# A change to a kernel

A Trainium2 kernel in raw Bass. Each change is traced through the code before it is run; then its result is given, and at the end why.

## The inputs

The reference program's inputs, by name, type and shape:

~~~text
L0_attn_u: float32 [4, 1024, 256]
L0_attn_Wq: float32 [256, 256]
L0_attn_bq: float32 [256]
L0_attn_Wk: float32 [256, 256]
L0_attn_bk: float32 [256]
L0_attn_Wv: float32 [256, 256]
L0_attn_bv: float32 [256]
L0_attn_ssm_k_kernel: float32 [256, 512]
L0_attn_ssm_k_D: float32 [256]
L0_attn_ssm_kernel: float32 [32, 512]
L0_attn_D: float32 [32]
L0_attn_Wo: float32 [256, 256]
L0_attn_bo: float32 [256]
L0_ffn_Wr: float32 [256, 8]
L0_ffn_W1: float32 [8, 256, 1024]
L0_ffn_W2: float32 [8, 1024, 256]
L0_c: float32 [4, 256]
L0_wmod: float32 [256, 1536]
~~~

## The kernel

This version passes the check below. Parts that the changes do not touch are left out, as marked.

~~~python
from contextlib import ExitStack, contextmanager
import numpy as np
import concourse.bass as bass
from concourse import mybir
ALU = mybir.AluOpType
ACT = mybir.ActivationFunctionType
AX = mybir.AxisListType
F32 = mybir.dt.float32
I32 = mybir.dt.int32
U32 = mybir.dt.uint32
F32R = mybir.dt.float32r
P = 128
B, L, D = 4, 1024, 256
TB = L // P
TILES = B * TB
DC = D // P
NJ = 8
HEADS = D // NJ
TAPS = 512
HALF = TAPS
FREQS = 2 * HALF
JT = FREQS // P
JR = JT // 2
JP = JT // 2
CT = HALF // P
BY_PARITY = (*range(0, CT, 2), *range(1, CT, 2))
OFFS = TAPS // P + 1
TOEP = OFFS * P
PAD = P + TAPS + P
E, F, TOPK = 8, 1024, 2
TOKENS = B * L
CAP = -(-TOKENS * TOPK * 5 // (4 * E))
SLOTS = E * CAP
FC = F // P
GROUP = 256
GT = GROUP // P
GROUPS = CAP // GROUP
PAIRS = (E - 2) // 2
FIRST, PAIR, LAST = range(GROUPS), range(GROUPS, 3 * GROUPS), range(GROUPS, 2 * GROUPS)
PIECE = 512
PIECES = 2 * DC * F // PIECE
PASSES = ((0, 0), (0, 1), (1, 0))
ROUNDS = 5
BITS = 30
LOGIT_BANK = (6, 6, 4, 5)
MODS = 6
SA, CA, GA, SB, CB, GB = range(MODS)
EPS = 1e-5
BANK = 512
ARENA = 27648
SPLIT = 184
def constants():
    block, parity, sample = np.meshgrid(np.arange(CT // 2), np.arange(2), np.arange(P), indexing="ij")
    t = (block * 2 * P + sample * 2 + parity).reshape(HALF, 1)
    m = np.arange(HALF // 2)[None, :]
    angle = 2 * np.pi * ((2 * m + 1) * t % (4 * HALF)) / (4 * HALF)
# ... lines 57 to 60 left out
    return {
        "dft": forward,
        "idft": np.ascontiguousarray(forward.T),
        "ident": np.eye(P, dtype=np.float32),
        "sign": np.stack([1.0 - 2.0 * (p % 2), 2.0 * (p % 2) - 1.0], 1).astype(np.float32),
        "group_ones": same.astype(np.float32),
        "group_before": (same & (p[:, None] < p[None, :])).astype(np.float32),
        "digit_int": np.tile(np.append(4 ** np.arange(BITS // 2 - 1, -1, -1)[:, None] * np.arange(1, 4), [0, 0, 0]).astype(np.int32), (P, 1)),
        "digit_unit": np.tile((4.0 ** np.arange(BITS // 2 - 1, -1, -1)).astype(np.float32), (P, 1)),
        "expert_id": np.tile(np.arange(E, dtype=np.float32), (P, 1)),
# ... lines 71 to 73 left out
class Chain:
    def __init__(self, eng, sem):
        self.eng, self.sem, self.base, self.n = eng, sem, 0, 0
    def link(self, instruction):
        self.n += 1
        instruction.then_inc(self.sem, 1)
        self.eng.wait_ge(self.sem, self.base + self.n)
    @contextmanager
    def loop(self, times, per):
        start = self.base + self.n
        with self.eng.Fori(0, times) as i:
            self.base, self.n = i * per + start, 0
            yield i
            assert self.n == per, (self.n, per)
        self.base, self.n = start + times * per, 0
def adaln_block(nc, u, w_qkv, b_all, k_taps, kD, ssm, sD, w_out, Wr, W1, W2, cT, wmod, K, out):
    with ExitStack() as ctx:
        def sb(name, shape, dt=F32):
            return ctx.enter_context(nc.sbuf_tensor(name, shape, dt))
        def sem(name):
            return ctx.enter_context(nc.semaphore(name))
# ... lines 95 to 97 left out
        ps = ctx.enter_context(nc.psum_tensor("ps", [P, 8, BANK], F32))
        def parts(name, start, shape):
            size = int(np.prod(shape[1:]))
            return parts_at(name, (start, start + size), shape)
        def parts_at(name, starts, shape):
            return [nc.alloc_sbuf_tensor_at(f"{name}_{part}", shape, F32R, offset=arena_at + 4 * start)
                    for start, part in zip(starts, ("high", "low"))]
        def region(start, size):
            return arena[:, start:start + size]
        R1, R2, FT, IT, KK0, WO0, WQ0, MA0, BI0, T0 = (
            0, 4096, 8192, 12288, 16384, 18432, 18944, 20480, 22528, 23552)
        kkT = region(T0, 1024).rearrange("p (c e) -> p c e", c=CT)
        kk_parity = region(T0 + 1024, 2048)
        wmod_sb = [region(start, MODS * D) for start in (FT + 2048, IT + 2048)]
        ssm_pad = region(MA0, PAD)
        mod_row = region(MA0 + PAD, 4 * D)
        kD_row = region(MA0 + PAD + 4 * D, D)
        clamp_a = region(T0 + 3072, D)
        clamp_b = region(T0 + 3328, D)
        x_buf = [region(R1 + 2048 * i, 2048).rearrange("p (t d) -> p t d", t=TB) for i in range(2)]
        h_full = [region(T0 + BANK * i, BANK) for i in range(2)]
        hT_parts = [parts_at(f"hT{i}", (R2 + 2048 * i, (FT, IT)[i] + 2048), [P, DC, L]) for i in range(2)]
        wqkv_parts = [parts_at("wqkv0", (KK0, KK0 + 1536), [P, 3 * D]),
                      parts_at("wqkv1", (KK0 + 768, MA0), [P, 3 * D])]
        wqkvT = region(WQ0, 1536).rearrange("p (c n) -> p c n", c=DC)
        woT = region(WO0, 512).rearrange("p (c n) -> p c n", c=DC)
        bias = region(BI0, 1024)
        dft = region(FT, 2048).rearrange("p (c m) -> p c m", c=CT)
        idft = region(IT, 2048).rearrange("p (j t) -> p j t", j=JP)
        kk_spec = region(KK0, 2048).rearrange("p (j e) -> p j e", j=JT)
        parity_spec = region(WQ0, 4096).rearrange("p (j h e) -> p j h e", j=JT, h=2)
        spec = region(R1, 4096).rearrange("p (j h e) -> p j h e", j=JT, h=2)
        folded_prod = region(R2, 4096).rearrange("p (j h e) -> p j h e", j=JT, h=2)
        tmp = [region(T0 + 2048 * i, 2048).rearrange("p (j h e) -> p j h e", j=JR, h=2) for i in range(2)]
        k_stage = region(FT + 2048, 2048).rearrange("p (c e) -> p c e", c=TB)
        kv_buf = [region(R1 + 2048 * i, 2048).rearrange("p (t i j) -> p t i j", t=TILES, i=NJ) for i in range(2)]
        kv_parts = [parts(f"kv{i}", FT + 4096 * i, [P, 2048]) for i in range(2)]
        toep_raw = [region(WQ0 + TOEP * i, TOEP) for i in range(2)]
        toep_parts = [parts(f"toep{i}", start, [P, TOEP]) for i, start in enumerate((KK0, MA0))]
        qy = [region(T0 + 512 * g, 512).rearrange("p (t i j) -> p t i j", t=2 * B, i=NJ) for g in range(4)]
        zero = region(T0 + 2048, 2048)
        mod_d = region(R2, 4096).rearrange("p (b m d) -> p b m d", b=B, m=4)
        x_again = [region(FT + 2048 * i, 2048).rearrange("p (t d) -> p t d", t=TB) for i in range(2)]
        yT = region(IT, 2048).rearrange("p (c t) -> p c t", c=DC)
        h2T = region(IT + 2048, 2048).rearrange("p (c t) -> p c t", c=DC)
        wo_gated = [region(KK0 + 512 * i, 512).rearrange("p (c n) -> p c n", c=DC) for i in range(2)]
        bo_gated = [region(KK0 + 1024 + 256 * i, 256) for i in range(2)]
        routing = region(MA0, 2048).rearrange("p (a t e) -> p a t e", a=8, t=TILES)
        logits, probs, top_v, top_f, first, second, routed, slot_t = (routing[:, a] for a in range(8))
        gate_l = region(T0, 256)
        is_gt = region(T0 + 256, 256)
        is_eq = region(T0 + 512, 256)
        scan = region(T0 + 768, 256)
        rank = region(T0 + 1024, 256)
        keep = region(T0 + 1280, 256)
        ones_l = region(T0 + 1536, 256)
        junk = [region(T0 + start, 256) for start in (1792, 3072, 3328)]
        picked = region(T0 + 2048, 256).rearrange("p (t e) -> p t e", t=TILES)
        top_i = region(T0 + 2304, 256).bitcast(U32).rearrange("p (t e) -> p t e", t=TILES)
        gate_cols = region(T0 + 2816, 256).rearrange("p (r e b q) -> p r e b q", r=2, e=E, b=B)
        row_max, row_sum, slot_tmp, slot_0, slot_1 = (region(T0 + 2560 + TILES * i, TILES) for i in range(5))
        slot = [slot_0, slot_1]
        w_raw = [qkv[:, 16 * i:16 * i + 16, 0:D] for i in range(2)]
        w1_parts = [parts(f"w1_{i}", start, [P, DC * F]) for i, start in enumerate((R1, IT))]
        w2_parts = [parts(f"w2_{i}", start, [P, FC * D]) for i, start in enumerate((FT, KK0))]
        hid_parts = parts("hidden", 20480, [P, FC * GROUP])
# ... lines 164 to 194 left out
        row_total = sb("row_total", [P, 1])
        before = sb("before", [P, 1])
        weight = [sb(f"weight{r}", [P, TILES]) for r in range(2)]
        to_slot = [sb(f"to_slot{r}", [P, TILES], U32) for r in range(2)]
        from_slot = [sb(f"from_slot{r}", [P, TILES], U32) for r in range(2)]
        mod_dram = nc.dram_tensor("mod_scratch", [B, 4 * D], F32)
        ssm_dram = nc.dram_tensor("ssm_scratch", [HEADS, PAD], F32)
        xe_dram = nc.dram_tensor("xe_scratch", [SLOTS + TOKENS, D], F32)
        ye_dram = nc.dram_tensor("ye_scratch", [SLOTS, D], F32)
        stage_done = [sem(f"stage{k}_done") for k in range(8)]
        chain_v, chain_s, chain_g = sem("vector_chain"), sem("scalar_chain"), sem("gpsimd_chain")
        consts_in, c_in, w_qkv_in, kk_in, kD_in, ssm_in, wmod_in, bias_in, dft_in, idft_in = (
            sem(n) for n in ("consts_in", "c_in", "w_qkv_in", "kk_in", "kD_in", "ssm_in", "wmod_in",
                             "bias_in", "dft_in", "idft_in"))
        eps_set, exp_c, siluT_ready, modT_psum, modT_ready, mod_psum, mod_read, mod_ready, mod_out = (
            sem(n) for n in ("eps_set", "exp_c", "siluT_ready", "modT_psum", "modT_ready", "mod_psum", "mod_read",
                             "mod_ready", "mod_out"))
        ident_in, wo_in = sem("ident_in"), sem("wo_in")
        kkT_ready, kk_spec_psum, ssm_ready, ssm_out = (
            sem(n) for n in ("kkT_ready",
                             "kk_spec_psum", "ssm_ready", "ssm_out"))
        kk_copied, kk_spec_ready = sem("kk_copied"), sem("kk_spec_ready")
        x_in = [sem(f"x_in{i}") for i in range(2)]
        w_qkv_high, w_qkv_low, h_full_ready, hT_low = (
            sem(n) for n in ("w_qkv_high", "w_qkv_low", "h_full_ready", "hT_low"))
        var_ready, std_ready, x_shift_ready, h_ready, hT_psum, hT_high, qkv_psum, qkv_ready = (
            sem(n) for n in ("var_ready", "std_ready", "x_shift_ready", "h_ready", "hT_psum", "hT_high", "qkv_psum",
                             "qkv_ready"))
        spec_psum, spec_ready, parity_used, conv_psum, conv_ready, k_turned = (
            sem(n) for n in ("spec_psum", "spec_ready", "parity_used", "conv_psum", "conv_ready", "k_turned"))
        fold_ready = [sem(f"fold_ready{parity}") for parity in range(2)]
        toep_in = [sem(f"toep_in{i}") for i in range(2)]
        toep_high, toep_low, kv_ready, kv_high, kv_low, mix_psum, mix_read, zero_set, xe_zeroed, mod_d_in = (
            sem(n) for n in ("toep_high", "toep_low", "kv_ready", "kv_high", "kv_low", "mix_psum", "mix_read", "zero_set", "xe_zeroed", "mod_d_in"))
        x_again_in = [sem(f"x_again_in{i}") for i in range(2)]
        wo_ready, x_ready, yT_psum, yT_ready, attn_psum, x2_ready, var2_ready, std2_ready = (
            sem(n) for n in ("wo_ready", "x_ready", "yT_psum", "yT_ready", "attn_psum", "x2_ready",
                             "var2_ready", "std2_ready"))
        shift_ready, norm2_ready, scaled2, h2_ready, h2T_psum, h2T_ready, logit_psum, logit_ready = (
            sem(n) for n in ("shift_ready", "norm2_ready", "scaled2", "h2_ready", "h2T_psum", "h2T_ready",
                             "logit_psum", "logit_ready"))
        centred, exp_done, gate_ready, gateT_psum, count_ready, count_psum, slots_ready, slotT_psum = (
            sem(n) for n in ("centred", "exp_done", "gate_ready", "gateT_psum", "count_ready",
                             "count_psum", "slots_ready", "slotT_psum"))
        rows_out = [sem(f"rows_out{r}") for r in range(2)]
        w_high, w_low, xeT_high, xeT_low, hid_high, hid_low = (
            sem(n) for n in ("w_high", "w_low", "xeT_high", "xeT_low", "hid_high", "hid_low"))
        waited, to_slot_ready = sem("waited"), sem("to_slot_ready")
        w_in = [sem(f"w_in{i}") for i in range(2)]
        xe_in = [sem(f"xe_in{i}") for i in range(2)]
        xeT_psum, hid_psum, ye_psum, ye_ready = (sem(n) for n in ("xeT_psum", "hid_psum", "ye_psum", "ye_ready"))
        ye_out = [sem(f"ye_out{i}") for i in range(2)]
        low_rows_in = [sem(f"low_rows_in{b}") for b in range(B)]
        high_rows_in = [[sem(f"high_rows_in{b}_{half}") for half in range(2)] for b in range(B)]
        weighted, out_ready, out_stored = sem("weighted"), sem("out_ready"), sem("out_stored")
        modT_ps = ps[:, 0, 0:4 * DC * B].rearrange("p (m c b) -> p m c b", m=4, c=DC)
        tile_view = qkv[:, :, :].rearrange("p (t b) n -> p t b n", b=B)
        def rows_of(b, lo, hi):
            return tile_view[:, :, bass.ds(b, 1), lo:hi].rearrange("p t o n -> p t (o n)")
        def mod_of(table, b, m, shape):
            return table[:, bass.ds(b, 1), m, :].to_broadcast(shape)
        ALL = [P, TB, D]
        HALF_ROW = TB // 2
        u_tiles = u.rearrange("b (t p) d -> b p t d", p=P)
        out_tiles = out.rearrange("b (t p) d -> b p t d", p=P)
        def stage_end(eng, k):
            eng.drain().then_inc(stage_done[k], 1)
            eng.wait_ge(stage_done[k], 5)
        def backwards(v):
            last = v[:, v.shape[1] - 1:v.shape[1]]
            return bass.AP(last.tensor, last.offset, [last.ap[0], [-1, v.shape[1]]])
        kv_flat = [region(R1 + 2048 * i, 2048) for i in range(2)]
        def parity_tiles(v, parity):
            return v.rearrange("p (j o) h e -> p o j h e", o=2)[:, parity]
        kk_parity_view = kk_parity.rearrange("p (j h e) -> p j h e", j=JT, h=1)
        kk_view = kk_spec.unsqueeze(2)
        real, imag = slice(0, JR), slice(JR, JT)
        def join_parities(engine, dst, src, part, e):
            even, odd = (parity_tiles(src[:, part, :, e], o) for o in range(2))
            mid = part.start + JR // 2
            engine.tensor_tensor(dst[:, part.start:mid, :, e], even, odd, ALU.add)
            return engine.tensor_tensor(dst[:, mid:part.stop, :, e], even, odd, ALU.subtract)
        def spectral_product(eng, engine, link, b, e, width):
            eng.wait_ge(spec_ready, JT * b + JT + 4)
            join_parities(engine, spec, parity_spec, real, e)
            link(join_parities(engine, spec, parity_spec, imag, e))
            eng.sem_inc(parity_used, 1)
            for i, (to, source) in enumerate(((real, imag), (imag, real))):
                factor = sign[:, 1 - i:2 - i]
                if engine is nc.vector:
                    last = engine.scalar_tensor_tensor(spec[:, to, 1, e], spec[:, source, 0, e], factor, spec[:, to, 1, e],
                                                       ALU.mult, ALU.add)
                else:
                    last = engine.tensor_scalar(tmp[i][:, :, 0, e], spec[:, source, 0, e], factor, None, ALU.mult)
            link(last)
            if engine is nc.gpsimd:
                for i, to in enumerate((real, imag)):
                    last = engine.tensor_tensor(spec[:, to, 1, e], spec[:, to, 1, e], tmp[i][:, :, 0, e], ALU.add)
                link(last)
            shape = [P, JR, 2, width]
            k_re, k_im = (kk_view[:, part, :, e].to_broadcast(shape) for part in (real, imag))
            s_re, s_im, t0, t1 = spec[:, real, :, e], spec[:, imag, :, e], tmp[0][:, :, :, e], tmp[1][:, :, :, e]
            engine.tensor_tensor(t0, k_re, s_re, ALU.mult)
            link(engine.tensor_tensor(t1, k_im, s_im, ALU.mult))
            link(engine.tensor_tensor(t0, t0, t1, ALU.subtract))
            engine.tensor_tensor(t1, k_re, s_im, ALU.mult)
            link(engine.tensor_tensor(s_re, k_im, s_re, ALU.mult))
            link(engine.tensor_tensor(s_im, t1, s_re, ALU.add))
            for parity, op in enumerate((ALU.add, ALU.subtract)):
                if b >= 1:
                    eng.wait_ge(conv_psum, CT * (b - 1) + (parity + 1) * CT // 2)
                for part, v in enumerate((t0, s_im)):
                    j = parity * JP + part * JP // 2
                    last = engine.tensor_tensor(folded_prod[:, j:j + JP // 2, :, e], v[:, 0:JP // 2], v[:, JP // 2:JP], op)
                link(last)
                eng.sem_inc(fold_ready[parity], 1)
        def w_piece(q, part, piece):
            table = (w1_parts if piece < PIECES // 2 else w2_parts)[q][part]
            start = PIECE * (piece % (PIECES // 2))
            return table[:, start:start + PIECE].rearrange("p (s f) -> p s f", f=D)
        def raw_piece(q, piece):
            return w_raw[q][:, 2 * piece:2 * piece + 2]
        block = ctx.enter_context(nc.Block())
        @block.sync
        def _(sp):
            sp.dma_start(c_sb[:], cT.rearrange("(c p) b -> p c b", p=P)).then_inc(c_in, 16)
            for dc in range(DC):
                sp.dma_start(wmod_sb[dc], wmod[dc * P:(dc + 1) * P, :]).then_inc(wmod_in, 16)
            sp.dma_start(x_buf[0], u_tiles[0]).then_inc(x_in[0], 16)
            sp.dma_start(ident[:], K["ident"]).then_inc(ident_in, 16)
            sp.dma_start(kkT.rearrange("p (c o) e -> p c (o e)", o=2),
                         k_taps.rearrange("(c p o) e -> p c (o e)", p=P, o=2)).then_inc(kk_in, 16)
            sp.dma_start(dft, K["dft"].rearrange("(c p) m -> p c m", p=P)).then_inc(dft_in, 16)
            sp.dma_start(x_buf[1], u_tiles[1]).then_inc(x_in[1], 16)
            sp.dma_start(wqkvT, w_qkv.rearrange("(c p) n -> p c n", p=P)).then_inc(w_qkv_in, 16)
            sp.dma_start(bias, b_all.to_broadcast([P, 4 * D])).then_inc(bias_in, 16)
            sp.wait_ge(ssm_ready, 2)
            sp.dma_start(ssm_dram[:, :], ssm_pad[0:HEADS, :]).then_inc(ssm_out, 16)
            sp.dma_start(idft, K["idft"].rearrange("(j p) t -> p j t", p=P)).then_inc(idft_in, 16)
            for dst, name in ((sign, "sign"), (group_ones, "group_ones"),
                              (group_before, "group_before"), (digit_int, "digit_int"),
                              (digit_unit, "digit_unit"), (expert_id, "expert_id"),
                              (slot_base, "slot_base"), (trash_slot, "trash_slot")):
                sp.dma_start(dst[:], K[name]).then_inc(consts_in, 16)
            sp.dma_start(wr_sb[:], Wr.rearrange("(c p) e -> p c e", p=P)).then_inc(consts_in, 16)
            for b in range(2, B):
# ... lines 341 to 349 left out
            def load_toeplitz(h):
                shifted = bass.AP(ssm_dram, h * PAD, [[1, P], [1, TOEP]])
                sp.dma_start(toep_raw[h % 2], shifted).then_inc(toep_in[h % 2], 16)
            with sp.Fori(0, B) as b:
                for parity in range(2):
                    sp.wait_ge(conv_ready, CT * b + CT + (parity + 1) * CT // 2)
                    for half in range(2):
                        dst = tile_view[parity::2, half::2, bass.ds(b, 1), 2 * D:3 * D].rearrange("p t o n -> p t (o n)")
                        sp.dma_start(dst, k_stage[half * P // 2:(half + 1) * P // 2, parity::2]).then_inc(k_turned, 16)
            sp.wait_ge(parity_used, 2 * B + 2)
            load_toeplitz(0)
# ... lines 361 to 388 left out
            def load_weights(e, q):
                for c in range(DC):
                    sp.dma_start(w_raw[q][:, 4 * c:4 * c + 4],
                                 w1_rows[bass.ds(e, 1), :, c].rearrange("o p s f -> (o p) s f")).then_inc(w_in[q], 16)
                sp.dma_start(w_raw[q][:, 8:16],
                             w2_rows[bass.ds(e, 1)].rearrange("o p c n -> (o p) c n")).then_inc(w_in[q], 16)
            def load_rows(n, s):
                sp.wait_ge(xeT_psum, n + 1)
                sp.dma_start(xe[s], xe_rows[bass.ds(n, 1)].rearrange("o p t d -> (o p) t d")).then_inc(xe_in[s], 16)
            def store_rows(n, s):
                sp.wait_ge(ye_ready, n + 1)
                sp.dma_start(ye_rows[bass.ds(n, 1)].rearrange("o p t d -> (o p) t d"), y_sb[s]).then_inc(ye_out[s], 16)
            def groups(pair, ks):
                for k in ks:
                    e, n = pair * 2 + k // GROUPS, pair * 2 * GROUPS + k
                    if ks is PAIR and k % GROUPS == 0:
                        sp.wait_ge(w_low, PIECES * e)
                        load_weights(e + 1, (k // GROUPS + 1) % 2)
                    if ks is FIRST and k + 2 == GROUPS:
                        sp.wait_ge(rows_out[1], 16 * TILES)
                    if ks is not LAST or k + 2 < 2 * GROUPS:
                        load_rows(n + 2, k % 2)
                    store_rows(n, k % 2)
# ... lines 412 to 426 left out
            sp.wait_ge(out_stored, 16 * 2 * B)
        @block.gpsimd
        def _(pool):
            chain = Chain(pool, chain_g)
            chain.link(nc.gpsimd.memset(ssm_pad[0:HEADS, :], 0.0))
            pool.dma_start(ssm_pad[0:HEADS, P:P + TAPS], ssm).then_inc(ssm_in, 16)
            pool.dma_start(sD_sb[:], sD.rearrange("(h o) -> h o", o=1)).then_inc(ssm_in, 16)
            pool.dma_start(kD_row[0:1, :], kD.rearrange("(o d) -> o d", o=1)).then_inc(kD_in, 16)
            pool.wait_ge(ssm_in, 32)
            nc.gpsimd.tensor_tensor(ssm_pad[0:HEADS, TOEP - 1:TOEP], ssm_pad[0:HEADS, TOEP - 1:TOEP], sD_sb[:],
                                    ALU.add).then_inc(ssm_ready, 2)
            pool.wait_ge(kk_in, 16)
            pool.wait_ge(kD_in, 16)
            nc.gpsimd.tensor_tensor(kkT[0:1, 0, :], kkT[0:1, 0, :], kD_row[0:1, :], ALU.add).then_inc(kkT_ready, 1)
            for dc in range(DC):
                pool.wait_ge(w_qkv_high, dc + 1)
                if dc == 1:
                    pool.wait_ge(ssm_out, 16)
                nc.gpsimd.tensor_tensor(wqkv_parts[dc][1][:], wqkvT[:, dc], wqkv_parts[dc][0][:].bitcast(F32),
                                        ALU.subtract).then_inc(w_qkv_low, 1)
            for b in range(B):
                for g in range(4):
                    high, low = (hT_parts[b % 2][a][:, g % 2, g // 2 * BANK:(g // 2 + 1) * BANK] for a in range(2))
                    pool.wait_ge(hT_high, 4 * b + g + 1)
                    nc.gpsimd.tensor_tensor(low, h_full[g % 2], high.bitcast(F32), ALU.subtract).then_inc(hT_low, 1)
            stage_end(pool, 0)
            pool.wait_ge(kk_spec_ready, 1)
            for b in range(B):
                spectral_product(pool, nc.gpsimd, chain.link, b, slice(SPLIT, D), D - SPLIT)
            stage_end(pool, 1)
            nc.gpsimd.memset(zero, 0.0).then_inc(zero_set, 1)
            with pool.Fori(0, HEADS // 2) as hh:
                for s in range(2):
                    h = hh * 2 + s
                    pool.wait_ge(toep_high, h + 1)
                    nc.gpsimd.tensor_tensor(toep_parts[s][1][:], backwards(toep_raw[s]), toep_parts[s][0][:].bitcast(F32),
                                            ALU.subtract).then_inc(toep_low, 1)
                    for g in range(4):
                        pool.wait_ge(kv_high, 4 * h + g + 1)
                        quarter = slice(512 * g, 512 * g + 512)
                        nc.gpsimd.tensor_tensor(kv_parts[s][1][:, quarter], kv_flat[s][:, quarter],
                                                kv_parts[s][0][:, quarter].bitcast(F32), ALU.subtract).then_inc(kv_low, 1)
            stage_end(pool, 2)
            def prepare_row(b):
                s = b % 2
                if b >= 2:
                    pool.wait_ge(x2_ready, b - 1)
                nc.gpsimd.tensor_tensor(wo_gated[s], woT, mod_d[:, b, 0:1, :].to_broadcast([P, DC, D]), ALU.mult).then_inc(wo_ready, 1)
                nc.gpsimd.tensor_tensor(bo_gated[s], bias[:, 3 * D:4 * D], mod_d[:, b, 0, :], ALU.mult).then_inc(wo_ready, 1)
                pool.wait_ge(wo_ready, 2 * b + 2)
                pool.wait_ge(x_again_in[s], 16 * (b // 2 + 1))
                nc.gpsimd.tensor_tensor(x_again[s], x_again[s], bo_gated[s].unsqueeze(1).to_broadcast(ALL), ALU.add).then_inc(x_ready, 1)
            pool.wait_ge(mod_d_in, 16 * B)
            pool.wait_ge(wo_in, 16)
            prepare_row(0)
            prepare_row(1)
            def shift_rows(b):
                pool.wait_ge(scaled2, b + 1)
                h2 = rows_of(b, 2 * D, 3 * D)
                nc.gpsimd.tensor_tensor(h2, h2, mod_d[:, b, 1:2, :].to_broadcast(ALL), ALU.add).then_inc(h2_ready, 1)
            for b in range(B):
                if b + 2 < B:
# ... lines 489 to 493 left out
            def weights_low(e, q, pieces):
                for piece in pieces:
                    pool.wait_ge(w_high, PIECES * e + piece + 1)
                    nc.gpsimd.tensor_tensor(w_piece(q, 1, piece), raw_piece(q, piece), w_piece(q, 0, piece).bitcast(F32),
                                            ALU.subtract).then_inc(w_low, 1)
            for e in range(2):
# ... lines 500 to 502 left out
            for r in range(2):
                pool.wait_ge(to_slot_ready, r + 1)
                for tile in range(TILES):
                    nc.gpsimd.indirect_dma_start(
                        xe_dram[:, :], bass.IndirectOffsetOnAxis(ap=to_slot[r][:, tile:tile + 1], axis=0),
                        qkv[:, tile, 2 * D:3 * D], None).then_inc(rows_out[r], 16)
# ... lines 509 to 513 left out
            def gather(r, tile, source, signal):
                nc.gpsimd.indirect_dma_start(
                    qkv[:, tile, 2 * D * (1 - r):2 * D * (1 - r) + D], None, source,
                    bass.IndirectOffsetOnAxis(ap=from_slot[r][:, tile:tile + 1], axis=0)).then_inc(signal, 16)
            def wait_stored(groups):
                for s in range(2):
                    pool.wait_ge(ye_out[s], 16 * ((groups + 1 - s) // 2 + 1))
# ... lines 521 to 539 left out
        def _(act):
            def copy(dst, src):
                return nc.scalar.activation(dst, src, ACT.Copy)
            act.wait_ge(c_in, 16)
            nc.scalar.activation(c_exp[:], c_sb[:], ACT.Exp, scale=-1.0).then_inc(exp_c, 1)
            act.wait_ge(eps_set, 1)
            def normalize_x(b):
                x = x_buf[b % 2]
                act.wait_ge(var_ready, b + 1)
                nc.scalar.activation(std[:], mean_var[:, :, 1], ACT.Sqrt, bias=eps[:]).then_inc(std_ready, 1)
                act.wait_ge(x_shift_ready, b + 1)
                for t in range(TB):
                    last = nc.scalar.activation(x[:, t, :], x[:, t, :], ACT.Identity,
                                                scale=std[:, t:t + 1], bias=shift[:, t:t + 1])
                last.then_inc(h_ready, 1)
            def h_high(b):
                for g in range(4):
                    half, dc = g // 2, g % 2
                    act.wait_ge(h_full_ready, 4 * b + g + 1)
                    copy(hT_parts[b % 2][0][:, dc, half * BANK:(half + 1) * BANK], h_full[g % 2]).then_inc(hT_high, 1)
# ... lines 560 to 573 left out
            def spec_out(b):
                for j in range(JT):
                    act.wait_ge(spec_psum, JT * b + j + 1)
                    if j == 0:
                        act.wait_ge(parity_used, 2 * b + 2)
                    copy(parity_spec[:, j].rearrange("p h e -> p (h e)"), ps[:, j % 4]).then_inc(spec_ready, 1)
            def conv_out(b):
                for i, c in enumerate(BY_PARITY):
                    act.wait_ge(conv_psum, CT * b + i + 1)
                    if i == 0:
                        act.wait_ge(k_turned, 64 * b + 64)
                    copy(k_stage[:, c::CT], ps[:, 4 + c].rearrange("p (h e) -> p h e", h=2)).then_inc(conv_ready, 1)
            spec_out(0)
            spec_out(1)
# ... lines 588 to 604 left out
            def y_turned(b):
                for g in range(4):
                    act.wait_ge(yT_psum, 4 * b + g + 1)
                    copy(yT[:, g // 2, (g % 2) * BANK:(g % 2 + 1) * BANK], ps[:, 4 + g % 2]).then_inc(yT_ready, 1)
            def normalize(b):
                act.wait_ge(var2_ready, b + 1)
                nc.scalar.activation(std[:], mean_var[:, :, 1], ACT.Sqrt, bias=eps[:]).then_inc(std2_ready, 1)
                act.wait_ge(shift_ready, b + 1)
                for t in range(TB):
                    last = nc.scalar.activation(tile_view[:, t, b, 2 * D:3 * D], tile_view[:, t, b, D:2 * D], ACT.Identity,
                                                scale=std[:, t:t + 1], bias=shift[:, t:t + 1])
                last.then_inc(norm2_ready, 1)
            def h2_turned(b):
                for g in range(4):
                    dc = g // 2
                    act.wait_ge(h2T_psum, 4 * b + g + 1)
                    nc.scalar.activation(h2T[:, dc, (g % 2) * BANK:(g % 2 + 1) * BANK], ps[:, 6 + g % 2], ACT.Identity,
                                         scale=modT[:, 3, dc, b:b + 1], bias=modT[:, 1, dc, b:b + 1]).then_inc(h2T_ready, 1)
            def exponentials(b):
                act.wait_ge(centred, b + 1)
                of_row = [v.rearrange("p (t b) e -> p t b e", b=B)[:, :, b] for v in (probs, logits)]
                nc.scalar.activation(*of_row, ACT.Exp).then_inc(exp_done, 1)
# ... lines 627 to 640 left out
            def weights_high(e, q, pieces):
                for piece in pieces:
                    copy(w_piece(q, 0, piece), raw_piece(q, piece)).then_inc(w_high, 1)
# ... lines 644 to 647 left out
            def weight_rows(b):
                act.wait_ge(low_rows_in[b], 16 * TB)
                for t in range(TB):
                    tile = t * B + b
                    row = qkv[:, tile, 2 * D:3 * D]
                    last = nc.scalar.activation(row, row, ACT.Copy, scale=weight[0][:, tile:tile + 1])
                last.then_inc(weighted, 1)
# ... lines 655 to 678 left out
        def _(dve):
            chain = Chain(dve, chain_v)
            link = chain.link
            def tt(o, a, b_, op):
                return nc.vector.tensor_tensor(o, a, b_, op)
            def tile_stats(b, t):
                return nc.vector.bn_stats(stats[:, t, :], x_buf[b % 2][:, t, :])
            def row_stats(b):
                dve.wait_ge(x_in[b % 2], 16 * (b // 2 + 1))
                for t in range(TB):
                    last = tile_stats(b, t)
                link(last)
            def finish_stats(b):
                if b >= 1:
                    dve.wait_ge(h_ready, b)
                for t in range(TB):
                    last = nc.vector.bn_aggr(mean_var[:, t, :], stats[:, t, :])
                last.then_inc(var_ready, 1)
                dve.wait_ge(std_ready, b + 1)
                link(nc.vector.reciprocal(std[:], std[:]))
                dve.wait_ge(var_ready, b + 1)
                nc.vector.scalar_tensor_tensor(shift[:], mean_var[:, :, 0], -1.0, std[:], ALU.mult, ALU.mult).then_inc(x_shift_ready, 1)
                dve.wait_ge(x_shift_ready, b + 1)
            def h_rows(b):
                for g in range(4):
                    dc = g % 2
                    dve.wait_ge(hT_psum, 4 * b + g + 1)
                    if 4 * b + g >= 2:
                        dve.wait_ge(hT_low, 4 * b + g - 1)
                    nc.vector.tensor_scalar(h_full[g % 2], ps[:, g], modT[:, 2, dc, b:b + 1], modT[:, 0, dc, b:b + 1],
                                            ALU.mult, ALU.add).then_inc(h_full_ready, 1)
            def clamp(m):
                v = mod_row[0:B, m * D:(m + 1) * D]
                link(nc.vector.tensor_scalar(clamp_b[0:B, :], v, -1.0, None, ALU.mult))
                nc.vector.tensor_scalar(clamp_a[0:B, :], v, 0.0, 2.0, ALU.is_ge, ALU.mult)
                link(tt(clamp_b[0:B, :], clamp_b[0:B, :], v, ALU.max))
                nc.vector.tensor_scalar_max(clamp_b[0:B, :], clamp_b[0:B, :], 0.25)
                link(nc.vector.tensor_scalar_add(clamp_a[0:B, :], clamp_a[0:B, :], -1.0))
                link(tt(v, clamp_a[0:B, :], clamp_b[0:B, :], ALU.mult))
# ... lines 718 to 737 left out
            dve.sem_inc(mix_read, 8)
            dve.sem_inc(mix_psum, 5)
            dve.sem_inc(ye_psum, 1)
            dve.sem_inc(xeT_psum, 2)
            for s in range(2):
                dve.sem_inc(ye_out[s], 16)
            nc.vector.memset(eps[:], EPS).then_inc(eps_set, 1)
            dve.wait_ge(exp_c, 1)
# ... lines 746 to 762 left out
            for b in range(B):
                qkv_out(b)
                if b + 2 < B:
                    finish_stats(b + 2)
            dve.sem_inc(mod_ready, 1)
            stage_end(dve, 0)
            for part in (real, imag):
                last = join_parities(nc.vector, kk_view, kk_parity_view, part, slice(0, D))
            link(last)
            dve.sem_inc(kk_spec_ready, 1)
            for b in range(B):
                spectral_product(dve, nc.vector, link, b, slice(0, SPLIT), SPLIT)
            stage_end(dve, 1)
            def products(h, s):
                for g in range(4):
                    tiles = slice(8 * g, 8 * g + 8)
                    k_i = qkv[:, tiles, bass.ds(h * NJ + 2 * D, NJ)].unsqueeze(3).to_broadcast([P, 8, NJ, NJ])
                    v_j = qkv[:, tiles, bass.ds(h * NJ + D, NJ)].unsqueeze(2).to_broadcast([P, 8, NJ, NJ])
                    tt(kv_buf[s][:, tiles], k_i, v_j, ALU.mult).then_inc(kv_ready, 1)
            def gate_and_sum(h, s):
                for g in range(4):
                    tiles = slice(8 * g, 8 * g + 8)
                    q_i = qkv[:, tiles, bass.ds(h * NJ, NJ)].unsqueeze(3).to_broadcast([P, 8, NJ, NJ])
                    dve.wait_ge(mix_psum, 4 * h + g + 6)
                    tt(qy[g], ps[:, 4 * s + g].rearrange("p (t i j) -> p t i j", t=8, i=NJ), q_i,
                       ALU.mult).then_inc(mix_read, 1)
                    dve.wait_ge(mix_read, 4 * h + g + 1 + 8)
                    dve.sem_inc(waited, 1)
                    nc.vector.tensor_reduce(qkv[:, tiles, bass.ds(h * NJ, NJ)],
                                            qy[g].rearrange("p t i j -> p t j i"), AX.X, ALU.add)
# ... lines 793 to 820 left out
            def scale_rows(b):
                dve.wait_ge(h2T_psum, 4 * b + 4)
                h2 = rows_of(b, 2 * D, 3 * D)
                tt(h2, h2, mod_d[:, b, 2:3, :].to_broadcast(ALL), ALU.mult).then_inc(scaled2, 1)
            def of_row(v, b):
                return v.rearrange("p (t b) e -> p t b e", b=B)[:, :, b] if len(v.shape) == 3 else v.rearrange("p (t b) -> p t b", b=B)[:, :, b]
            ROW = [P, TB, E]
            def centre_logits(b):
                row, greatest = of_row(logits, b), of_row(row_max, b)
                dve.wait_ge(logit_psum, b + 1)
                nc.vector.tensor_copy(row, ps[:, LOGIT_BANK[b], 0:TB * E].rearrange("p (t e) -> p t e", t=TB)).then_inc(logit_ready, 1)
                dve.wait_ge(logit_ready, b + 1)
                link(nc.vector.tensor_reduce(greatest, row, AX.X, ALU.max))
                tt(row, row, greatest.unsqueeze(2).to_broadcast(ROW), ALU.subtract).then_inc(centred, 1)
# ... lines 835 to 934 left out
            def add_low_rows(b):
                dve.wait_ge(weighted, b + 1)
                rows, x2 = rows_of(b, 2 * D, 3 * D), rows_of(b, D, 2 * D)
                link(tt(rows, rows, mod_of(mod_d, b, 3, ALL), ALU.mult))
                link(tt(x2, x2, rows, ALU.add))
            def groups(pair, ks):
                for k in ks:
                    n = pair * 2 * GROUPS + k
                    for a in range(4):
                        dve.wait_ge(hid_high, 4 * n + a + 1)
                        part = slice(512 * a, 512 * a + 512)
                        nc.vector.scalar_tensor_tensor(hid_parts[1][:, part], ps[:, a], 0.0, hid_parts[0][:, part].bitcast(F32),
                                                       ALU.max, ALU.subtract).then_inc(hid_low, 1)
                    if ks is not LAST or k < 2 * GROUPS - 1:
                        dve.wait_ge(xeT_high, n + 2)
                        tt(xeT_parts[1][:], ps[:, 6], xeT_parts[0][:].bitcast(F32), ALU.subtract).then_inc(xeT_low, 1)
                    dve.wait_ge(ye_psum, n + 2)
                    dve.wait_ge(ye_out[k % 2], (pair * GROUPS + k // 2 + 1) * 16)
                    nc.vector.tensor_copy(y_sb[k % 2].rearrange("p t d -> p (t d)"), ps[:, 4 + k % 2]).then_inc(ye_ready, 1)
                    if ks is LAST:
                        for b in {7: (0,), 8: (1,), 9: (2, 3)}.get(k, ()):
                            add_low_rows(b)
# ... lines 957 to 975 left out
        def _(pe):
            mm, transpose = nc.tensor.matmul, nc.tensor.transpose
            pe.wait_ge(siluT_ready, 1)
            pe.wait_ge(wmod_in, 32)
            for i, m in enumerate((SA, SB, CA, CB)):
                for dc in range(DC):
                    for c in range(DC):
                        last = mm(modT_ps[:, i, dc], wmod_sb[c][:, m * D + dc * P:m * D + (dc + 1) * P], siluT[:, c, :],
                                  start=c == 0, stop=c == DC - 1)
            last.then_inc(modT_psum, 1)
            for a in range(2):
                for c in range(DC):
                    last = mm(ps[0:B, 1 + a, :], siluT[:, c, :], wmod_sb[c][:, (1 + a) * BANK:(2 + a) * BANK],
                              start=c == 0, stop=c == DC - 1)
                last.then_inc(mod_psum, 1)
            def h_transposes(b):
                pe.wait_ge(h_ready, b + 1)
                for g in range(4):
                    half, dc = g // 2, g % 2
                    if b >= 1:
                        pe.wait_ge(h_full_ready, 4 * (b - 1) + g + 1)
                    for t in range(4):
                        last = transpose(ps[:, g, t * P:(t + 1) * P],
                                         x_buf[b % 2][:, half * 4 + t, dc * P:(dc + 1) * P], ident[:])
                    last.then_inc(hT_psum, 1)
            def qkv_products(b, half):
                pe.wait_ge(hT_low, 4 * b + 2 * half + 2)
                for tb in range(half * TB // 2, (half + 1) * TB // 2):
# ... lines 1004 to 1010 left out
                    for lo, hi, times in ((0, 512, in_order), (512, 768, every_other)):
                        for dc in range(DC):
                            for i, (a, x) in enumerate(PASSES):
                                last = mm(ps[:, bank + lo // BANK, 0:hi - lo], hT_parts[b % 2][a][:, dc, times],
                                          wqkv_parts[dc][x][:, lo:hi], start=dc == 0 and i == 0, stop=dc == DC - 1 and i == 2)
                    last.then_inc(qkv_psum, 1)
            pe.wait_ge(dft_in, 16)
            pe.wait_ge(kkT_ready, 1)
            for j in range(JP):
                for parity in range(2):
                    for c in range(parity, CT, 2):
                        last = mm(ps[:, 4 + j, parity * D:(parity + 1) * D], dft[:, c, j * P:(j + 1) * P], kkT[:, c, :],
                                  start=c == parity, stop=c == CT - 2 + parity)
                if j % 2:
                    last.then_inc(kk_spec_psum, 1)
            pe.wait_ge(ident_in, 16)
            pe.wait_ge(modT_ready, 2)
            pe.wait_ge(mod_read, 1)
            h_transposes(0)
            pe.wait_ge(w_qkv_low, 2)
            for b in range(B):
                qkv_products(b, 0)
                if b + 1 < B:
                    h_transposes(b + 1)
                qkv_products(b, 1)
            stage_end(pe, 0)
            pe.wait_ge(idft_in, 16)
            def forward(b, groups=range(JT)):
                for n in groups:
                    j, parity = n // 2, n % 2
                    pe.wait_ge(spec_ready, JT * b + n + 1)
                    for c in range(parity, CT, 2):
                        halves = tile_view[:, c::CT, bass.ds(b, 1), 2 * D:3 * D].rearrange("p h o n -> p h (o n)")
                        last = mm(ps[:, n % 4].rearrange("p (h e) -> p h e", h=2), dft[:, c, j * P:(j + 1) * P], halves,
                                  start=c == parity, stop=c == CT - 2 + parity)
                    last.then_inc(spec_psum, 1)
            def inverse(b):
                for i, c in enumerate(BY_PARITY):
                    if i % 2 == 0:
                        pe.wait_ge(fold_ready[i // 2], 2 * b + 2)
                    pe.wait_ge(conv_ready, CT * b + i + 1)
                    for j in range(JP):
                        last = mm(ps[:, 4 + c], idft[:, j, c * P:(c + 1) * P], folded_prod[:, c % 2 * JP + j].rearrange("p h e -> p (h e)"),
                                  start=j == 0, stop=j == JP - 1)
                    last.then_inc(conv_psum, 1)
            forward(0)
            forward(1)
            forward(2, range(JT // 2))
            inverse(0)
            forward(2, range(JT // 2, JT))
            forward(3)
            for b in range(1, B):
                inverse(b)
            stage_end(pe, 1)
            with pe.Fori(0, HEADS // 2) as hh:
                for s in range(2):
                    h = hh * 2 + s
                    pe.wait_ge(toep_low, h + 1)
                    for g in range(4):
                        pe.wait_ge(kv_low, 4 * h + g + 1)
                        pe.wait_ge(mix_read, 4 * h + g + 1)
                        steps = []
                        for o in range(OFFS):
                            lo = max(2 * g, o)
                            if lo <= 2 * g + 1:
                                steps.append((o, lo))
                        for n, (o, lo) in enumerate(steps):
                            cnt = (2 * g + 2 - lo) * B
                            src = slice((lo - o) * B * 64, (lo - o) * B * 64 + cnt * 64)
                            for i, (a, x) in enumerate(PASSES):
                                last = mm(ps[:, 4 * s + g, (lo - 2 * g) * B * 64:BANK],
                                          toep_parts[s][a][:, o * P:(o + 1) * P], kv_parts[s][x][:, src],
                                          start=n == 0 and i == 0, stop=n == len(steps) - 1 and i == 2)
                        last.then_inc(mix_psum, 1)
            stage_end(pe, 2)
            def y_transposes(b):
                for g in range(4):
                    if g >= 2:
                        pe.wait_ge(yT_ready, 4 * b + g - 1)
                    for t in range(4):
                        tb = (g % 2) * 4 + t
                        last = transpose(ps[:, 4 + g % 2, t * P:(t + 1) * P],
                                         tile_view[:, tb, b, (g // 2) * P:(g // 2 + 1) * P], ident[:])
                    last.then_inc(yT_psum, 1)
            def attention_out(b):
                pe.wait_ge(yT_ready, 4 * b + 4)
                pe.wait_ge(wo_ready, 2 * b + 1)
                if b >= 1:
                    pe.wait_ge(x2_ready, b)
                for tb in range(TB):
                    for cc in range(DC):
                        last = mm(ps[:, tb // 2, (tb % 2) * D:(tb % 2 + 1) * D], yT[:, cc, tb * P:(tb + 1) * P],
                                  wo_gated[b % 2][:, cc, :], start=cc == 0, stop=cc == DC - 1)
                last.then_inc(attn_psum, 1)
            def h2_transposes(b):
                pe.wait_ge(norm2_ready, b + 1)
                if 1 <= b < B - 1:
                    pe.wait_ge(logit_ready, b)
                for g in range(4):
                    if g >= 2:
                        pe.wait_ge(h2T_ready, 4 * b + g - 1)
                    for t in range(4):
                        tb = (g % 2) * 4 + t
                        last = transpose(ps[:, 6 + g % 2, t * P:(t + 1) * P],
                                         tile_view[:, tb, b, 2 * D + (g // 2) * P:2 * D + (g // 2 + 1) * P], ident[:])
                    last.then_inc(h2T_psum, 1)
            def router(b):
                pe.wait_ge(h2T_ready, 4 * b + 4)
                for tb in range(TB):
                    for cc in range(DC):
                        last = mm(ps[:, LOGIT_BANK[b], tb * E:(tb + 1) * E], h2T[:, cc, tb * P:(tb + 1) * P], wr_sb[:, cc, :],
                                  start=cc == 0, stop=cc == DC - 1)
                last.then_inc(logit_psum, 1)
# ... lines 1124 to 1139 left out
            with pe.Fori(0, BITS // 2) as i:
                pe.wait_ge(count_ready, i + 1)
                mm(ps[:, 1, 0:3], group_ones[:], count[:], start=True, stop=True).then_inc(count_psum, 1)
            pe.wait_ge(count_ready, BITS // 2 + 1)
            mm(ps[:, 1, 0:1], group_ones[:], count[:, 0:1], start=True, stop=True).then_inc(count_psum, 1)
            for n in (2, 3):
                pe.wait_ge(count_ready, BITS // 2 + n)
                mm(ps[:, 1, 0:1], group_before[:], row_total[:], start=True, stop=True).then_inc(count_psum, 1)
            pe.wait_ge(slots_ready, 1)
            for par in range(2):
# ... lines 1150 to 1152 left out
            def transpose_rows(count, s):
                pe.wait_ge(xe_in[s], 16 * count)
                for dc in range(DC):
                    for t in range(GT):
                        last = transpose(ps[:, 6, dc * GROUP + t * P:dc * GROUP + (t + 1) * P],
                                         xe[s][:, t, dc * P:(dc + 1) * P], ident[:])
                last.then_inc(xeT_psum, 1)
            def groups(pair, ks):
                for k in ks:
# ... lines 1162 to 1166 left out
                    for f in range(FC):
                        for dc in range(DC):
                            for i, (a, x) in enumerate(PASSES):
                                last = mm(ps[:, f // 2, (f % 2) * GROUP:(f % 2 + 1) * GROUP],
                                          w1_parts[q][a][:, dc * F + f * P:dc * F + (f + 1) * P],
                                          xeT_parts[x][:, dc * GROUP:(dc + 1) * GROUP],
                                          start=dc == 0 and i == 0, stop=dc == DC - 1 and i == 2)
                        if f % 2:
                            last.then_inc(hid_psum, 1)
                    if ks is not LAST or g < GROUPS - 1:
                        transpose_rows(pair * GROUPS + (k + 1) // 2 + 1, (k + 1) % 2)
                    for t in range(GT):
                        for f in range(FC):
                            if t == 0 and f % 2 == 0:
                                pe.wait_ge(hid_low, 4 * n + f // 2 + 1)
                            for i, (a, x) in enumerate(PASSES):
                                last = mm(ps[:, 4 + s, t * D:(t + 1) * D],
                                          hid_parts[a][:, f * GROUP + t * P:f * GROUP + (t + 1) * P],
                                          w2_parts[q][x][:, f * D:(f + 1) * D],
                                          start=f == 0 and i == 0, stop=f == FC - 1 and i == 2)
                    last.then_inc(ye_psum, 1)
            transpose_rows(1, 0)
# ... lines 1189 to 1192 left out
def kernel(**inputs):
# ... lines 1194 to 1215 left out
    for name, a in laid_out.items():
        a = np.ascontiguousarray(a)
        arrays[f"in_{name}"] = a
        args.append(nc.dram_tensor(f"in_{name}", a.shape, mybir.dt.from_np(a.dtype), kind="ExternalInput").ap())
    for name, a in constants().items():
        arrays[f"const_{name}"] = a
        tables[name] = nc.dram_tensor(f"const_{name}", a.shape, mybir.dt.from_np(a.dtype), kind="ExternalInput").ap()
    out = nc.dram_tensor("out", [B, L, D], F32, kind="ExternalOutput").ap()
    adaln_block(nc, *args, tables, out)
    r = run_bass_kernel_spmd(nc, [arrays], core_ids=[0])
    return r.results[0]["out"]
~~~

## The check

Each version is built for the chip and then run in the instruction-level simulator with its race detector on. The run must end, and the outputs must be finite and agree with the reference within bounds. A version can fail by a data race, a semaphore race, a deadlock, NaN or inf, wrong values, a read of memory that it has not written, or a refusal by the build. The simulator fills memory that was never written with NaN and refuses most reads of bytes that still belong to an earlier tile.

## Change 1, to the kernel above

~~~diff
--- before.py
+++ after.py
@@ -127,7 +127,8 @@
         kk_spec = region(KK0, 2048).rearrange("p (j e) -> p j e", j=JT)
         parity_spec = region(WQ0, 4096).rearrange("p (j h e) -> p j h e", j=JT, h=2)
         spec = region(R1, 4096).rearrange("p (j h e) -> p j h e", j=JT, h=2)
-        folded_prod = region(R2, 4096).rearrange("p (j h e) -> p j h e", j=JT, h=2)
+        folded_even, folded_odd_0, folded_odd_1 = (region(start, 2048).rearrange("p (j h e) -> p j h e", j=JP, h=2)
+                                                   for start in (R2, R2 + 2048, IT + 2048))
         tmp = [region(T0 + 2048 * i, 2048).rearrange("p (j h e) -> p j h e", j=JR, h=2) for i in range(2)]
         k_stage = region(FT + 2048, 2048).rearrange("p (c e) -> p c e", c=TB)
         kv_buf = [region(R1 + 2048 * i, 2048).rearrange("p (t i j) -> p t i j", t=TILES, i=NJ) for i in range(2)]
@@ -274,6 +275,8 @@
             mid = part.start + JR // 2
             engine.tensor_tensor(dst[:, part.start:mid, :, e], even, odd, ALU.add)
             return engine.tensor_tensor(dst[:, mid:part.stop, :, e], even, odd, ALU.subtract)
+        def folded(b, parity):
+            return (folded_odd_0, folded_odd_1)[b % 2] if parity else folded_even
         def spectral_product(eng, engine, link, b, e, width):
             eng.wait_ge(spec_ready, JT * b + JT + 4)
             join_parities(engine, spec, parity_spec, real, e)
@@ -301,11 +304,11 @@
             link(engine.tensor_tensor(s_re, k_im, s_re, ALU.mult))
             link(engine.tensor_tensor(s_im, t1, s_re, ALU.add))
             for parity, op in enumerate((ALU.add, ALU.subtract)):
-                if b >= 1:
-                    eng.wait_ge(conv_psum, CT * (b - 1) + (parity + 1) * CT // 2)
+                if b >= 1 and parity == 0:
+                    eng.wait_ge(conv_psum, CT * (b - 1) + CT // 2)
                 for part, v in enumerate((t0, s_im)):
-                    j = parity * JP + part * JP // 2
-                    last = engine.tensor_tensor(folded_prod[:, j:j + JP // 2, :, e], v[:, 0:JP // 2], v[:, JP // 2:JP], op)
+                    j = part * JP // 2
+                    last = engine.tensor_tensor(folded(b, parity)[:, j:j + JP // 2, :, e], v[:, 0:JP // 2], v[:, JP // 2:JP], op)
                 link(last)
                 eng.sem_inc(fold_ready[parity], 1)
         def w_piece(q, part, piece):
@@ -1050,7 +1053,7 @@
                         pe.wait_ge(fold_ready[i // 2], 2 * b + 2)
                     pe.wait_ge(conv_ready, CT * b + i + 1)
                     for j in range(JP):
-                        last = mm(ps[:, 4 + c], idft[:, j, c * P:(c + 1) * P], folded_prod[:, c % 2 * JP + j].rearrange("p h e -> p (h e)"),
+                        last = mm(ps[:, 4 + c], idft[:, j, c * P:(c + 1) * P], folded(b, c % 2)[:, j].rearrange("p h e -> p (h e)"),
                                   start=j == 0, stop=j == JP - 1)
                     last.then_inc(conv_psum, 1)
             forward(0)
~~~

### Trace

1. The diff, hunk by hunk.
 - Views: `folded_prod` (`R2`, 4096 words) becomes `folded_even` at 4096..6144, `folded_odd_0` at 6144..8192 and `folded_odd_1` at `IT + 2048`, 14336..16384; each is `[P, JP, 2, D]`, with JP = 4.
 - New helper `folded(b, parity)`: the even view always, the odd view by `b % 2`.
 - `spectral_product`: the wait on `conv_psum` stays for parity 0 only, and the parity 1 wait goes. The writes go through `folded`. `fold_ready[parity]` keeps its increments.
 - PE `inverse`: the moving operand becomes `folded(b, c % 2)[:, j]`.

2. Shapes and indices. JT = FREQS // P = 8, JP = 4, CT = 4. Each view holds 4 * 2 * 256 = 2048 words, which matches its region. The writes use `j = part * JP // 2`, so 0 and 2, each for two rows: rows 0..3 are all written. Columns `e` are 0:184 by the vector engine and 184:256 by gpsimd. The reader takes j = 0..3, with parity c % 2. Under the old indexing the odd half began at row 4, which is word R2 + 2048, exactly `folded_odd_0`. The operands are SBUF float32 for both engines, and the matmul's moving operand is 512 wide. No byte is read under a new name before its writer has had its turn in the code.

3. Does `folded_odd_1` sit on live bytes? Words 14336..16384 also belong to `wmod_sb[1]`, to the low part of `hT_parts[1]` at `IT + 2048`, to `h2T`, to the low half of `kv_parts[1]` (base FT + 4096 = IT, low at IT + 2048), and to the low half of `w1_parts[1]` (base IT). `wmod_sb` and `hT_parts` are used in stage 0, and every compute engine passes `stage_end(..., 0)` with `wait_ge(stage_done[k], 5)` before its stage 1 loop. `kv_parts` are written after `stage_end(..., 1)`, `h2T` after stage 2, and `w1_parts` after stage 3. In stage 1 `idft` occupies 12288..14336 and `k_stage` 10240..12288, both below 14336. `KK0` begins at 16384. The region is free by the printed lines; lines 341 to 349 of the sync queue are left out and are not used here.

4. Is an odd buffer rewritten before the matmuls have read it? Take b = 1: `folded_odd_1` has had no earlier writer in this stage. Take b = 2: `folded_odd_0` was read by `inverse(0)`, whose last increment makes `conv_psum` 4. The wait kept for parity 0 at b = 2 is `CT * 1 + 2` = 6, and it precedes the parity 1 write on the same engine. The Trainium skill's tensor engine page says matmuls start and complete in program order, so 6 implies that `inverse(0)` is finished. For b = 3 the wait is 10, and `inverse(1)` ends at 8. The buffer reuse is closed.

5. Even buffer at b = 1: the wait is `conv_psum` >= 2, the two even columns of `inverse(0)`. For b = 2 it is 6, for b = 3 it is 10. `BY_PARITY` is (0, 2, 1, 3), so the first two increments of each batch are the even ones. Closed as well.

6. What else did the removed wait hold? At parity 1 the old code waited for `CT * (b - 1) + 4`, the end of the odd columns of b - 1. Those columns start only after
 `pe.wait_ge(fold_ready[i // 2], 2 * b + 2)` with i = 2. So the old wait also kept an engine from incrementing `fold_ready[1]` for batch b until PE had passed its wait for batch b - 1. Two engines increment that one semaphore, once each per batch.

7. Can two increments by one engine now meet PE's wait? Batch 0: PE waits for `fold_ready[0]` >= 2, which takes vector and gpsimd even folds of batch 0. It runs c = 0 and c = 2, and `conv_psum` reaches 2. Then it waits for `fold_ready[1]` >= 2. Meanwhile the vector engine has incremented `fold_ready[1]` for batch 0 (value 1) and goes on to batch 1. Its waits there are `spec_ready` >= 8 + 8 + 4 = 20, and `conv_psum` >= 2, which is met. It folds even, then, with no further wait on PE, folds odd and increments `fold_ready[1]`: value 2. If gpsimd has not yet finished its odd fold of batch 0, PE passes and reads columns 184:256 of `folded_odd_0` that gpsimd has not written.

8. Does some other line order gpsimd's odd fold of batch 0 before the vector engine's odd increment of batch 1?
 - `spec_ready` for batch 1: `spec_out(1)` waits for `parity_used` >= 4. The sync queue's wait `2 * B + 2` after four batches of two shows that it starts from 2, so 4 needs both joins of batch 0. Gpsimd's join precedes its fold, so this gives nothing about the fold.
 - `spec_out(2)` would need gpsimd's join of batch 1, which follows its odd fold of batch 0; the vector engine's batch 1 needs only 20 from `spec_ready`, plus whatever offset is already counted in. With an initial 4 that is the end of `spec_out(1)`.
 - PE order: `forward(1)` and the first half of `forward(2)` come before `inverse(0)`, so no odd column lies in front of batch 1's spectra.
 - `conv_psum` >= 2 proves only gpsimd's even fold: its odd fold follows on its own queue, past the `sem_inc` of `fold_ready[0]`.
 No line closes it.

9. A middle trip, b = 1: PE waits for `fold_ready[1]` >= 4. The vector engine at b = 2 passes `conv_psum` >= 6 after the even columns of `inverse(1)`. Its odd folds of 1 and 2 with both of batch 0 make 4, gpsimd's odd fold of 1 missing. The same holds at b = 2 with 6. At b = 3 no later batch exists. `fold_ready[0]` stays sound, because the kept wait lies after PE's even wait of the previous batch.

10. Does the actual pace hide it? Gpsimd needs only two small folds, while the vector engine must do a whole product for batch 1, so values may well come out right in a run. The ordering is absent all the same, and the race detector judges ordering. The resulting unordered read of `folded_odd_0` is a consequence of the semaphore being met by the wrong increment.

11. Weighing. No deadlock arises, since only a wait was removed; shapes, space and buffer reuse hold. What remains is the increment of `fold_ready[1]` for batch b + 1, not ordered with PE's wait for batch b. The expected failure is a semaphore race on `fold_ready[1]`, ahead of any data race that could follow from it.

Verdict before the run: it fails with a semaphore race (chance of passing: 7 in 100).

### Result

The version failed with a semaphore race.

~~~text
SemaphoreRace: Pool (I-592) increments semaphore 159:fold_ready1 from 2 to 3 and is not ordered after PE (I-4453)'s wait for it >= 2, which can be met by DVE (I-2355) (incremented it to 2) and also by this update: on hardware the wait may pass after either.
~~~

## Trying a fix

Steps 6 to 9 found it, with the engines' roles swapped: Pool (I-592) raises `fold_ready1` to 3 for batch 1, unordered with PE's wait for 2, which DVE's increment can meet. A repair can keep neighbouring batches' odd counts apart, as the two odd buffers are.

~~~diff
--- before.py
+++ after.py
@@ -224,5 +224,5 @@
         spec_psum, spec_ready, parity_used, conv_psum, conv_ready, k_turned = (
             sem(n) for n in ("spec_psum", "spec_ready", "parity_used", "conv_psum", "conv_ready", "k_turned"))
-        fold_ready = [sem(f"fold_ready{parity}") for parity in range(2)]
+        fold_ready = [sem(f"fold_ready{i}") for i in range(3)]
         toep_in = [sem(f"toep_in{i}") for i in range(2)]
         toep_high, toep_low, kv_ready, kv_high, kv_low, mix_psum, mix_read, zero_set, xe_zeroed, mod_d_in = (
@@ -311,5 +311,5 @@
                     last = engine.tensor_tensor(folded(b, parity)[:, j:j + JP // 2, :, e], v[:, 0:JP // 2], v[:, JP // 2:JP], op)
                 link(last)
-                eng.sem_inc(fold_ready[parity], 1)
+                eng.sem_inc(fold_ready[parity * (1 + b % 2)], 1)
         def w_piece(q, part, piece):
             table = (w1_parts if piece < PIECES // 2 else w2_parts)[q][part]
@@ -1051,5 +1051,5 @@
                 for i, c in enumerate(BY_PARITY):
                     if i % 2 == 0:
-                        pe.wait_ge(fold_ready[i // 2], 2 * b + 2)
+                        pe.wait_ge(fold_ready[i // 2 * (1 + b % 2)], 2 * (b // 2 if i else b) + 2)
                     pe.wait_ge(conv_ready, CT * b + i + 1)
                     for j in range(JP):
~~~

Batches 0 and 2 share one odd semaphore, 1 and 3 the other, with waits for 2 and then 4. Batch 2's odd increments follow `conv_psum` >= 6 and batch 3's follow 10, so PE's odd wait of two batches earlier is past. The even count is unchanged. The new risks are one more semaphore, with 159 the number in the message and 256 in all, and a fault that the race hid; both look small. Chance of passing: 93 in 100.

The patched version passed the check.

The run confirms that the race on `fold_ready1` is gone and that no second fault shows in the simulator; the patched version was not run on a chip. The patch cures the fault: each odd buffer has its own count, no wait is added, and the parity 1 wait stays out. It gives up one more semaphore. Putting the removed wait just before the odd `sem_inc`, after the fold's writes, is another place to mend.

## Why change 1 failed

The deciding rule is the message's: "on hardware the wait may pass after either". For a wait for at least a count, an uncounted increment is safe when it is ordered after the wait, or after the increments that the wait counted.

Before the change, the parity 1 wait for `conv_psum` >= `CT * (b - 1) + CT` gave the first order. Without it, at b = 0, neither order is left. A chip could let PE read unfinished columns of `folded_odd_0`; no run showed it.

The trace in hindsight. Step 6 decided it, and steps 7 and 8 hold. Step 9 is false at b = 1. PE runs `forward(3)` before `inverse(1)`, and its last four groups wait for `spec_ready` >= 29 to 32, while `spec_out(2)` ends at 28. So the first copy of `spec_out(3)` must be done, and it waits for `parity_used` >= 8. From a start of 2 that takes both engines' joins of batch 2, which follow their odd increments of batch 1. Gpsimd's odd fold of batch 1 therefore cannot be missing: a batch 2 odd increment is ordered after all four that PE's wait for 4 counts. Step 9's case at b = 2 holds, since no line orders gpsimd's odd fold of batch 2 before the vector engine's odd increment of batch 3. Recounted, step 8's 20 for `spec_ready` at b = 1 is 8 + 8 + 4, and step 9's 4 and 6 equal `2 * b + 2`. Step 7 let the vector engine run ahead with gpsimd's fold missing; the message shows the mirror case. Step 3 leaves aside sync lines that are not printed, and step 8 infers starting values of 2 and 4 from printed waits. The patched version keeps the three buffers and still leaves out the parity 1 wait, so the buffer reuse argued in steps 3 to 5 stands in the simulator.

To carry over. When a wait is removed because a buffer got a second copy, check whether it also kept two engines that increment one shared semaphore from running a batch ahead of the reader's wait. Running ahead is a race only where the early increment is also not ordered after the increments that the wait counted.
